# A change to a kernel

A Trainium2 kernel in raw Bass. Each change is traced through the code before it is run; then its result is given, and at the end why.

## The inputs

From the reference program:

~~~python
kernel_name = 'mk_lm_tower_d1_tok_ids512_r4_e1dd5a'
~~~

The reference program's inputs, by name, type and shape:

~~~text
x: int32 [16, 256]
L0_tok_pos_table: float32 [512, 128]
L0_tok_nest_table: float32 [16, 128]
L0_tok_seg_table: float32 [8, 128]
L0_tok_W: float32 [384, 128]
L0_attn_w_qkv: float32 [1536, 128]
L0_attn_w_out: float32 [128, 512]
L0_attn_b_out: float32 [128]
L0_attn_proj: float32 [64, 64]
L0_ffn_Wg: float32 [128, 8]
L0_ffn_bg: float32 [8]
L0_ffn_W1: float32 [8, 128, 512]
L0_ffn_b1: float32 [8, 512]
L0_ffn_W2: float32 [8, 512, 128]
L0_ffn_b2: float32 [8, 128]
~~~

## The kernel

This version passes the check below. Parts that the changes do not touch are left out, as marked.

~~~python
from contextlib import ExitStack
import concourse.bass as bass
from concourse import mybir
class Steps:
    def __init__(self, eng, sem):
        self.eng, self.sem, self.base, self.count = eng, sem, 0, 0
    def done(self, instruction):
        self.add(instruction)
        self.wait()
    def add(self, instruction):
        instruction.then_inc(self.sem, 1)
        self.count += 1
    def wait(self):
        self.eng.wait_ge(self.sem, self.base + self.count)
def span(start, size):
    return slice(start, start + size) if isinstance(start, int) else bass.ds(start, size)
def wait(eng, sem, count):
    if not isinstance(count, int) or count > 0:
        eng.wait_ge(sem, count)
def lm_tower_kernel(nc, x, pos_table, nest_table, seg_table, tok_w, w_qkv, w_out, b_out, proj,
# ... lines 21 to 28 left out
    AX = mybir.AxisListType
    B, S = x.shape
    P = 128
    D = tok_w.shape[1]
    SEQS = B
    TILES = B * S // P
    HEADS, DH = 8, 64
    HC = HEADS // 2
    HD = HEADS * DH
    NNEST, NSEG = nest_table.shape[0], seg_table.shape[0]
    E = w_gate.shape[1]
    E_BITS = (E - 1).bit_length()
    FF = w_one.shape[2]
    FC = FF // P
    TOP = 2
# ... lines 44 to 46 left out
    TR = SLOT * PARTS
    CHOICES = TOP * B * S
    CAP = B * S + P
    FTILES = CHOICES // P + E
# ... lines 51 to 53 left out
    ROW = D + 2 * E
    PLACES = CHOICES + E * P + EMPTIES * P
    L0, L1 = 4, SEQS - 2
    LAST = (SEQS - 2, SEQS - 1)
    HEAD_SEQS = 2
# ... lines 59 to 64 stand in the diff
        for p in range(-2, L0):
            body(p, p % 2, p // 2)
        start = step.base + step.count if step else 0
        with eng.Fori(0, (L1 - L0) // 2) as i:
            if step:
                step.base, step.count = start + i * per, 0
            for a in range(2):
                body(2 * i + L0 + a, a, i + L0 // 2)
            if step:
# ... lines 74 to 108 stand in the diff
            body(n, n % RING, n // RING, experts(n - first))
    ctx = ExitStack()
    with ctx:
        def sb(name, shape, dt=f32):
            return ctx.enter_context(nc.sbuf_tensor(name, shape, dt))
        def pb(name, shape):
            return ctx.enter_context(nc.psum_tensor(name, shape, f32))
        def sem(name):
            return ctx.enter_context(nc.semaphore(name))
        ident = sb("ident", [P, P])
        before = sb("before", [P, P], bf16)
# ... lines 120 to 131 left out
        expert_at = sb("expert_at", [P, E + 1])
        token_id = sb("token_id", [P, TILES])
        tile_id = sb("tile_id", [P, FTILES])
        pad_rows = sb("pad_rows", [P, E, ROW])
        empty_rows = sb("empty_rows", [P, EMPTIES, ROW])
        tok_rows = sb("tok_rows", [P, 3, D])
# ... lines 138 to 148 left out
        b1_rows = sb("b1_rows", [E * FC, P])
        b1_T = sb("b1_T", [P, E * FC])
        rows_T = sb("rows_T", [P, 2 * P + 2 * TR])
# ... lines 152 to 186 left out
        qT = sb("qT", [P, 2, HC, P])
# ... lines 188 to 190 left out
        oT = sb("oT", [P, 2, HC, P])
        h = sb("h", [P, TILES, D])
        stats2 = sb("stats2", [P, 2, 6])
        moments2 = sb("moments2", [P, 2, 2, 2])
        rstd2 = sb("rstd2", [P, 2, 2])
        shift2 = sb("shift2", [P, 2, 2])
        rows = sb("rows", [P, 3, 2, ROW])
# ... lines 198 to 201 left out
        below = sb("below", [P, 2, E])
        exps = sb("exps", [P, 2, E])
# ... lines 204 to 214 left out
        next_row = sb("next_row", [P, E])
        row_at = sb("row_at", [P, 2, E])
        row_id = sb("row_id", [P, 3, 2, TOP], i32)
        rows_used = sb("rows_used", [P, E])
        rows_up = sb("rows_up", [P, E], i32)
        tiles_of = sb("tiles_of", [P, E], i32)
# ... lines 221 to 230 stand in the diff
        group_f = sb("group_f", [P, FTILES // RING])
        group_experts = sb("group_experts", [P, FTILES // RING], i32)
        tile_row = sb("tile_row", [P, FTILES], i32)
        pad_at = sb("pad_at", [P, E], i32)
        spent = qkv_rows[:, :, :].rearrange("p a c -> p (a c)")
        slot_rows = spent[:, 0:RING * ROW].rearrange("p (a r) -> p a r", a=RING)
# ... lines 237 to 244 left out
        Y_TILES = 4
        y_first = sb("y_first", [P, TILES, D])
        y_second = sb("y_second", [P, TILES, D])
        ps_q = pb("ps_q", [P, HD])
        ps_k = pb("ps_k", [P, HD])
        ps_vc = pb("ps_vc", [P, HD])
        ps_qT = pb("ps_qT", [P, HD])
        ps_out = pb("ps_out", [P, 2, HD])
# ... lines 253 to 259 stand in the diff
        slots_dram = nc.dram_tensor("slots_dram", [SLOTS, ROW], f32)
        y_dram = nc.dram_tensor("y_dram", [PLACES, D], f32)
# ... lines 262 to 266 left out
        s_ffn_w = sem("ffn_weights_in")
        s_zero = sem("rows_zeroed")
        s_ident = sem("ident_made")
        s_const = sem("constants_made")
# ... lines 271 to 287 left out
        s_xh, s_xl = sem("xT_hi_ready"), sem("xT_lo_ready")
# ... lines 289 to 295 left out
        s_y, s_h2 = sem("y_done"), sem("h2_ready")
        s_mom2, s_rstd2 = sem("moments2_ready"), sem("rstd2_ready")
        s_xhat2 = sem("xhat2_ready")
        s_x2T, s_x2Tr = sem("x2T_done"), sem("x2T_ready")
        s_lg, s_lgr = sem("logits_done"), sem("logits_read")
        s_below, s_exps = sem("logits_below_top"), sem("gate_exps_ready")
        s_mask = sem("mask_ready")
        s_rank, s_rankr = sem("ranks_done"), sem("ranks_read")
# ... lines 304 to 309 stand in the diff
        s_tiles = sem("slot_tiles_known")
        s_groups = sem("group_experts_known")
        s_pad_at = sem("padding_places_known")
        s_pad = sem("padding_in_slots")
        s_slot = [sem(f"slot_rows_in{a}") for a in range(RING)]
# ... lines 315 to 319 left out
        s_placed = [sem(f"y_in_dram{a}") for a in range(RING)]
        s_back = [sem(f"y_in{c}") for c in range(TILES // Y_TILES)]
# ... lines 322 to 331 stand in the diff
            return 2 if isinstance(p, int) and p == SEQS - 1 else a
        def weighed(eng, p):
            if isinstance(p, int) and p in LAST:
                eng.wait_ge(s_last_weighed, p - LAST[0] + 1)
            else:
                wait(eng, s_weighed, p + 1)
        def load_tables(eng, r):
            eng.dma_start(nest_rows[SLOT * r:SLOT * r + NNEST, :], nest_table[:, :]).then_inc(s_emb_w, 16)
            eng.dma_start(seg_rows[SLOT * r + NNEST:SLOT * r + NNEST + NSEG, :], seg_table[:, :]).then_inc(s_emb_w, 16)
        @block.sync
        def _(sp):
            sp.dma_start(tokens[:, :], x[:, :]).then_inc(s_tok, 16)
            sp.dma_start(tok_rows[:, :, :], tok_w.rearrange("(a p) h -> p a h", p=P)).then_inc(s_emb_w, 16)
            sp.dma_start(pos_rows[:, :, :], pos_table[0:S, :].rearrange("(a p) h -> p a h", p=P)).then_inc(s_emb_w, 16)
            sp.wait_ge(s_zero, 1)
# ... lines 347 to 351 left out
            sp.wait_ge(s_ids, 1)
            sp.dma_start(ids_dram[1, :, :], segments[:, :]).then_inc(s_ids_out, 16)
            sp.wait_ge(s_ids, 2)
            sp.dma_start(ids_dram[0, :, :], nesting[:, :]).then_inc(s_ids_out, 16)
            sp.wait_ge(s_ids_out, 32)
            for first, last, done in ((0, HEAD_SEQS, s_row_head), (HEAD_SEQS, B, s_row)):
                for r in range(PARTS):
# ... lines 359 to 367 stand in the diff
            for e in range(E):
                sp.dma_start(w2_all[:, e, 0:FC * D].rearrange("p (c d) -> p c d", c=FC),
                             w_two[e, :, :].rearrange("(c p) d -> p c d", p=P)).then_inc(s_ffn_w, 16)
# ... lines 371 to 383 stand in the diff
                if live(n, FTILES) and live(n + RING, FTILES):
# ... lines 385 to 390 stand in the diff
            for c in range(TILES // Y_TILES):
                at = c * Y_TILES * P
                for k, dst in enumerate((y_first, y_second)):
                    sp.dma_start(dst[:, c * Y_TILES:c * Y_TILES + Y_TILES, :],
                                 y_dram[k * B * S + at:k * B * S + at + Y_TILES * P, :]
                                 .rearrange("(j p) d -> p j d", p=P)).then_inc(s_back[c], 16)
        @block.gpsimd
        def _(pool):
# ... lines 399 to 447 left out
            def scale_and_shift(p, a, mom, rs, sh, mom_sem, out_sem):
                pool.wait_ge(mom_sem, p + 1)
                step.done(nc.gpsimd.tensor_tensor(rs[:, a, :], mom[:, a, :, 1], ln_eps[:, :], ALU.add))
                step.done(nc.gpsimd.tensor_tensor(rs[:, a, :], rs[:, a, :], minus_half[:, :], ALU.pow))
                step.done(nc.gpsimd.tensor_tensor(sh[:, a, :], mom[:, a, :, 0], rs[:, a, :], ALU.mult))
                nc.gpsimd.tensor_tensor(sh[:, a, :], zero[:, :], sh[:, a, :], ALU.subtract).then_inc(out_sem, 1)
            def weigh(p, a):
# ... lines 455 to 470 left out
                step.done(nc.gpsimd.tensor_tensor(chosen_w[:, :, :, :], chosen[:, :, :, :],
                                                  weight[:, :, :, None].to_broadcast([P, 2, TOP, E]), ALU.mult))
                nc.gpsimd.tensor_tensor(rows[:, place_of(p, a), :, D:D + E], chosen_w[:, :, 0, :], chosen_w[:, :, 1, :],
                                        ALU.add).then_inc(s_weighed, 1)
            def scatter(p, a, first=0, last=2 * TOP):
                pool.wait_ge(s_id, p + 1)
                take_wait()
# ... lines 478 to 500 stand in the diff
                if live(n, FTILES):
                    pool.wait_ge(s_yr, n + 1)
                    take_wait()
# ... lines 504 to 509 stand in the diff
            act.dma_start(qkv_rows[:, :, :], w_qkv.rearrange("(a p) c -> p a c", p=P)).then_inc(s_att_w, 16)
            act.dma_start(out_rows[:, :], w_out[:, :]).then_inc(s_att_w, 16)
# ... lines 512 to 516 left out
            act.dma_start(gate_b[:, :], b_gate.rearrange("(o d) -> o d", o=1).to_broadcast([P, E])).then_inc(s_gate_w, 16)
            act.wait_ge(s_t1, 1)
            nc.scalar.activation(rows_T[:, :], ps_q[:, 0:2 * P + 2 * TR], ACT.Copy).then_inc(s_t1c, 1)
            act.wait_ge(s_t1, 2)
            nc.scalar.activation(proj_T[:, :], ps_k[:, 0:P], ACT.Copy).then_inc(s_t1c, 1)
            act.wait_ge(s_t1, 3)
            nc.scalar.activation(out_w[:, :, :], ps_qT[:, :], ACT.Copy).then_inc(s_hi, 1)
# ... lines 524 to 548 left out
            def context_copy(t, a):
                act.wait_ge(s_c, t + 1)
                nc.scalar.activation(context[0:DH, a, :, 0, :], ps_ctx[0:DH], ACT.Copy)
                nc.scalar.activation(context[DH:P, a, :, 1, :], ps_ctx[DH:P], ACT.Copy).then_inc(s_cr, 1)
            def oT_copy(t, a):
                act.wait_ge(s_oT, t + 1)
                nc.scalar.activation(oT[:, a, :, :], ps_oy[:, :], ACT.Copy).then_inc(s_oTr, 1)
            def x2T_copy(p, a):
                act.wait_ge(s_x2T, p + 1)
                nc.scalar.activation(x2T[:, a, :], ps_ln[:, 0:S], ACT.Copy).then_inc(s_x2Tr, 1)
            def normalize(p, a, rs, sh, dst, rstd_sem, out_sem):
                act.wait_ge(rstd_sem, p + 1)
                for k in range(2):
# ... lines 562 to 567 stand in the diff
                    if j == 1 and live(p - 2):
                        x2T_copy(p - 2, a)
                    if live(p):
                        context_copy(t, j)
                    if live(t - 1, TILES):
                        oT_copy(t - 1, 1 - j)
                    if live(t + 1, TILES):
                        q_exp(t + 1, 1 - j)
                    if j == 0 and live(p + 1):
                        xT_high(p + 1, 1 - a)
# ... lines 578 to 603 stand in the diff
                    act.wait_ge(s_sT, n + 2)
                    nc.scalar.activation(sT[:, (a + 1) % 2, :], ps_slot[:, 0:P], ACT.Copy).then_inc(s_sTr, 1)
                if live(n, FTILES):
                    act.wait_ge(s_up[0], n + 1)
                    wait(act, s_down, n - 1)
# ... lines 609 to 612 left out
                if live(n - 2, FTILES):
                    b = (a - 2) % RING
                    act.wait_ge(s_yb, n - 1)
                    if live(n - 2 - RING, FTILES):
# ... lines 617 to 622 stand in the diff
                act.dma_start(out.rearrange("b s d -> (b s) d")[c * Y_TILES * P:(c + 1) * Y_TILES * P, :]
                              .rearrange("(j p) d -> p j d", p=P),
                              y_first[:, c * Y_TILES:c * Y_TILES + Y_TILES, :]).then_inc(s_out, 16)
            act.wait_ge(s_out, 16 * TILES // Y_TILES)
        @block.vector
        def _(dve):
# ... lines 629 to 634 left out
            nc.vector.tensor_scalar(segments[:, :], seg_int[:, :], float(NNEST), None, ALU.add).then_inc(s_ids, 1)
# ... lines 636 to 675 left out
            def stats_of(p, st):
                for j in range(2):
                    last = nc.vector.bn_stats(st[:, j, :], h[:, span(2 * p + j, 1), :].rearrange("p o d -> p (o d)"))
                step.add(last)
            def moments_of(a, st, mom, out_sem):
                for j in range(2):
                    last = nc.vector.bn_aggr(mom[:, a, j, :], st[:, j, :])
                last.then_inc(out_sem, 1)
# ... lines 684 to 713 left out
            def residual(t):
                dve.wait_ge(s_y, t + 1)
                at = h[:, span(t, 1), :].rearrange("p o d -> p (o d)")
                nc.vector.tensor_tensor(at, ps_oy[:, 0:D], at, ALU.add).then_inc(s_h2, 1)
            def read_logits(p):
                dve.wait_ge(s_lg, p + 1)
                nc.vector.tensor_tensor(logits[:, :, :], ps_ln[:, 0:2 * E].rearrange("p (j e) -> p j e", j=2),
                                        gate_b[:, None, :].to_broadcast([P, 2, E]), ALU.add).then_inc(s_lgr, 1)
            def find_top():
                for j in range(2):
                    last = nc.vector.max(top[:, j, :], logits[:, j, :])
                step.add(last)
            def find_top_ids():
                for j in range(2):
                    last = nc.vector.max_index(top_id[:, j, :], top[:, j, :], logits[:, j, :])
                step.add(last)
            def below_top():
                nc.vector.tensor_tensor(below[:, :, :], top[:, :, :], top[:, :, 0:1].to_broadcast([P, 2, E]),
                                        ALU.subtract).then_inc(s_below, 1)
            def choose(p):
                weighed(dve, p - 1)
                step.done(nc.vector.tensor_tensor(
                    chosen[:, :, :, :], expert_id[:, None, None, :].to_broadcast([P, 2, TOP, E]),
                    top_id[:, :, 0:TOP, None].to_broadcast([P, 2, TOP, E]), ALU.is_equal))
                nc.vector.tensor_tensor(mask[:, :, :], chosen[:, :, 0, :], chosen[:, :, 1, :], ALU.add)\
                    .then_inc(s_mask, 1)
            def read_ranks(p):
                dve.wait_ge(s_rank, p + 1)
                step.add(nc.vector.tensor_tensor(row_at[:, :, :], ps_ln[:, 0:2 * E].rearrange("p (j e) -> p j e", j=2),
                                                 next_row[:, None, :].to_broadcast([P, 2, E]), ALU.add))
            def move_next_row():
                nc.vector.tensor_tensor(next_row[:, :], ps_ln[:, 2 * E:3 * E], next_row[:, :], ALU.add)\
                    .then_inc(s_rankr, 1)
            def rows_of_choices():
                step.add(nc.vector.tensor_tensor(chosen_at[:, :, :, :], chosen[:, :, :, :],
                                                 row_at[:, :, None, :].to_broadcast([P, 2, TOP, E]), ALU.mult))
            def give_rows(p, a):
                nc.vector.tensor_reduce(row_id[:, place_of(p, a), :, :], chosen_at[:, :, :, :], AX.X, ALU.max).then_inc(s_id, 1)
# ... lines 752 to 839 left out
            def weigh_last(p, a):
                dve.wait_ge(s_exps, p + 1)
# ... lines 842 to 846 left out
                step.done(nc.vector.tensor_tensor(last_weight[:, :, 1], last_weight[:, :, 0], exps[:, :, 1], ALU.mult))
                nc.vector.scalar_tensor_tensor(rows[:, place_of(p, a), :, D + E:ROW], chosen[:, :, 1, :], float(B * S),
                                               token_id[:, 2 * p:2 * p + 2, None].to_broadcast([P, 2, E]),
                                               ALU.mult, ALU.add)
                step.done(nc.vector.tensor_tensor(last_chosen_w[:, :, :, :], chosen[:, :, :, :],
# ... lines 852 to 898 stand in the diff
            def slot_tile(n, a, i, experts):
                if live(n, FTILES):
                    dve.wait_ge(s_up[1], n + 1)
                    wait(dve, s_down, n - 1)
                    for c in BLOCKS[1]:
                        at = (c - BLOCKS[1][0]) * P
# ... lines 905 to 912 left out
                if live(n + 1, FTILES):
                    wait(dve, s_yb, n - 1)
                    nc.vector.tensor_copy(w2_tile[:, (a + 1) % 3, :], w2_all[:, :, :].rearrange("p e d -> p (e d)")
                                          [:, bass.ds(experts[1] * ((FC + 1) * D), (FC + 1) * D)]).then_inc(s_w2, 1)
                if live(n + 2, FTILES):
                    nc.vector.tensor_copy(w1_tile[:, (a + 2) % 3, :], w1_all[:, bass.ds(experts[2] * FF, FF)])\
                        .then_inc(s_w1, 1)
                if live(n - 1, FTILES):
                    dve.wait_ge(s_down, n)
# ... lines 922 to 927 stand in the diff
                dve.wait_ge(s_back[c], 16 * TOP)
                step.done(nc.vector.tensor_tensor(y_first[:, at, :], y_first[:, at, :], y_second[:, at, :], ALU.add))
                nc.vector.tensor_tensor(y_first[:, at, :], y_first[:, at, :], h[:, at, :], ALU.add).then_inc(s_tot, 1)
        @block.tensor
        def _(pe):
            pe.wait_ge(s_ident, 1)
            pe.wait_ge(s_emb_w, 16 * EMB_DMAS)
# ... lines 935 to 938 left out
            nc.tensor.transpose(ps_q[:, 2 * P + TR:2 * P + 2 * TR], seg_rows[:, :], ident[0:TR, 0:TR]).then_inc(s_t1, 1)
            pe.wait_ge(s_att_w, 16 * ATT_DMAS)
# ... lines 941 to 964 left out
            def warm_up(count, ps):
                for _ in range(count):
                    nc.tensor.matmul(ps, part_ones[:, :], row_of[:, 0:HD], start=True, stop=True)
# ... lines 968 to 1011 left out
            def out_product(t, a):
# ... lines 1013 to 1015 left out
                for c in range(HC):
                    at = c % 2 * 2 * (DH + 1)
# ... lines 1018 to 1020 left out
            def o_transpose(t, a):
                pe.wait_ge(s_or, t + 1)
                wait(pe, s_h2, t)
                for c in range(HC):
                    last = nc.tensor.transpose(ps_oy[:, c * P:c * P + P], heads_out[:, a, c * P:c * P + P], idn)
                last.then_inc(s_oT, 1)
            def y_product(t, a):
                pe.wait_ge(s_oTr, t + 1)
                nc.tensor.matmul(ps_oy[:, 0:D], part_ones[:, :], table[:, 1, :], start=True, stop=False)
                for c in range(HC):
                    last = nc.tensor.matmul(ps_oy[:, 0:D], oT[:, a, c, :], out_w[:, c, :], start=False, stop=(c == HC - 1))
                last.then_inc(s_y, 1)
            def x2_transpose(p, a):
# ... lines 1034 to 1041 left out
            def gate_product(p, a):
                pe.wait_ge(s_x2Tr, p + 1)
                if live(p + 4):
                    pe.wait_ge(s_h, p + 5)
                for j in range(2):
                    last = nc.tensor.matmul(ps_ln[:, j * E:j * E + E], x2T[:, a, j * P:j * P + P], gate_w[:, :],
                                            start=True, stop=True)
                last.then_inc(s_lg, 1)
            def rank_product(p):
# ... lines 1051 to 1057 left out
            def sequence(p, a, half):
                for j in range(2):
# ... lines 1060 to 1070 left out
                        context_product(t, j)
                    if j == 1 and live(p + 2):
                        embed(p + 2, a)
                    if j == 0 and live(p - 3):
                        rank_product(p - 3)
                    if live(t - 1, TILES):
                        o_transpose(t - 1, 1 - j)
                    if more:
                        k_product(t + 1, na, nj)
                    if j == 1 and live(p - 2):
                        gate_product(p - 2, a)
# ... lines 1082 to 1088 left out
                    if live(t - 1, TILES):
                        y_product(t - 1, 1 - j)
# ... lines 1091 to 1100 stand in the diff
                    pe.wait_ge(s_slot[b], 16 * (i + 1 if b == a + 1 else i + 2))
                    wait(pe, s_sTr, n + 1)
                    nc.tensor.transpose(ps_slot[:, 0:P], slot_rows[:, b, 0:D], idn).then_inc(s_sT, 1)
                if live(n, FTILES):
                    pe.wait_ge(s_sTr, n + 1)
                    pe.wait_ge(s_w1, n + 1)
                    for half in range(2):
                        wait(pe, s_hid[half], n - 1)
                        for c in BLOCKS[half]:
                            at = (c - BLOCKS[half][0]) * P
# ... lines 1111 to 1118 stand in the diff
                        pe.wait_ge(s_hid[half], n)
                    pe.wait_ge(s_w2, n)
                    wait(pe, s_yb, n - 2)
                    for c in range(FC):
# ... lines 1123 to 1128 stand in the diff
        'L0_ffn_W2', 'L0_ffn_b2']
_OUT = (16, 256, 128)
def kernel(**inputs):
# ... lines 1132 to 1145 left out
~~~

## The check

Each version is built for the chip and then run in the instruction-level simulator with its race detector on. The run must end, and the outputs must be finite and agree with the reference within bounds. A version can fail by a data race, a semaphore race, a deadlock, NaN or inf, wrong values, a read of memory that it has not written, or a refusal by the build. The simulator fills memory that was never written with NaN and refuses most reads of bytes that still belong to an earlier tile. The race detector takes semaphore waits and drains, with what follows from them, as order. Queue order serves between TensorE's matmuls and transposes, except in the row-tile case below; on another engine it does not order a compute instruction's write after an earlier compute instruction's read, whatever the distance. It also counts as data races, when nothing orders them, two engines on one PSUM bank and 32-partition quadrant, reads included; two matmuls from different row tiles of one tiling mode into one bank and quadrant; and two Pool instructions in which different Q7 cores both read or both write the same 16 partitions, the cores being counted from each operand's start partition. A wait on an engine's compute instruction covers its earlier compute instructions. Most reads of SBUF or PSUM bytes last written under another tensor's name are refused, padding included.

## Change 1, to the kernel above

~~~diff
--- before.py
+++ after.py
@@ -59,6 +59,10 @@
     RING = 6
     DIGITS = RING + 2
     assert DIGITS * E_BITS <= 24
+    EARLY_SEQS = L1 - 2
+    EARLY = 4 * RING
+    LATER = FTILES - EARLY
+    assert TOP * EARLY_SEQS * S // P - E + 1 >= EARLY
     def live(n, count=SEQS):
         return not isinstance(n, int) or 0 <= n < count
     def sequences(eng, step, body, per=None):
@@ -74,35 +78,48 @@
                 assert step.count == per, step.count
         if step:
             step.base, step.count = start + per * ((L1 - L0) // 2), 0
-        for p in range(L1, SEQS + 3):
+        for p in range(L1, SEQS):
             body(p, p % 2, p // 2)
+    def load_experts(eng, groups, group):
+        if groups is None:
+            return lambda at: None
+        word = eng.value_load(groups[0:1, span(group, 1)], min_val=0, max_val=E ** DIGITS - 1)
+        taken = {}
+        def taken_out(at):
+            if at not in taken:
+                taken[at] = eng.snap((word >> (E_BITS * at)) & (E - 1))
+            return taken[at]
+        def experts(at):
+            return [taken_out(k) if 0 <= k < DIGITS else None for k in range(at, at + 3)]
+        return experts
+    class EarlyTiles:
+        def __init__(self, eng, body, groups=None, known=None):
+            self.eng, self.body, self.groups, self.known = eng, body, groups, known
+            self.next, self.experts = -2, None
+        def run(self, count):
+            for n in range(self.next, self.next + count):
+                if n == EARLY - 2 and self.known is not None:
+                    self.eng.wait_ge(self.known, 2)
+                if n == -2 or n == EARLY - 2 or (n > 0 and n % RING == 0):
+                    self.experts = load_experts(self.eng, self.groups, max(n, 0) // RING)
+                self.body(n, n % RING, n // RING, self.experts(n - max(n, 0) // RING * RING))
+            self.next += count
+        def rest(self):
+            self.run(EARLY - self.next)
     def slot_tiles(eng, body, step=None, per=None, groups=None):
         def load(group):
-            if groups is None:
-                return lambda at: None
-            word = eng.value_load(groups[0:1, span(group, 1)], min_val=0, max_val=E ** DIGITS - 1)
-            taken = {}
-            def taken_out(at):
-                if at not in taken:
-                    taken[at] = eng.snap((word >> (E_BITS * at)) & (E - 1))
-                return taken[at]
-            def experts(at):
-                return [taken_out(k) if 0 <= k < DIGITS else None for k in range(at, at + 3)]
-            return experts
-        experts = load(0)
-        for n in range(-2, RING):
-            body(n, n % RING, n // RING, experts(n))
+            return load_experts(eng, groups, group)
         start = step.base + step.count if step else 0
-        with eng.Fori(1, FTILES // RING - 1) as i:
+        with eng.Fori(EARLY // RING, FTILES // RING - 1) as i:
             experts = load(i)
             if step:
-                step.base, step.count = start + (i - 1) * per, 0
+                step.base, step.count = start + (i - EARLY // RING) * per, 0
             for a in range(RING):
                 body(i * RING + a, a, i, experts(a))
             if step:
                 assert step.count == per, step.count
         if step:
-            step.base, step.count = start + per * (FTILES // RING - 2), 0
+            step.base, step.count = start + per * (FTILES // RING - 1 - EARLY // RING), 0
         first = FTILES - RING
         experts = load(FTILES // RING - 1)
         for n in range(first, FTILES + 2):
@@ -221,10 +238,14 @@
         tiles_to = sb("tiles_to", [P, E])
         shift_at = sb("shift_at", [P, E + 1])
         shift_by = sb("shift_by", [P, E])
-        past = qT[:, :, :, :].rearrange("p a c t -> p (a c t)")[:, 0:FTILES * E].rearrange("p (n e) -> p n e", e=E)
-        past_by = oT[:, :, :, :].rearrange("p a c t -> p (a c t)")[:, 0:FTILES * E].rearrange("p (n e) -> p n e", e=E)
-        expert_f = sb("expert_f", [P, FTILES])
-        first_f = sb("first_f", [P, FTILES])
+        past = tok_rows[:, :, :].rearrange("p a d -> p (a d)")[:, 0:LATER * E].rearrange("p (n e) -> p n e", e=E)
+        past_by = rows_T[:, 0:LATER * E].rearrange("p (n e) -> p n e", e=E)
+        taken_to = sb("taken_to", [P, E])
+        taken = sb("taken", [P, E])
+        later_at = sb("later_at", [P, E + 1])
+        later_row = sb("later_row", [P, LATER])
+        expert_f = sb("expert_f", [P, LATER])
+        first_f = sb("first_f", [P, LATER])
         tile_expert = sb("tile_expert", [P, FTILES + RING])
         digit = sb("digit", [P, RING])
         digits = sb("digits", [P, FTILES // RING, RING])
@@ -253,7 +274,8 @@
         ps_oy = pb("ps_oy", [P, HD])
         ps_ln = pb("ps_ln", [P, HD])
         ps_ctx = ps_vc[:, 0:HC * (DH + 1)].rearrange("p (c d) -> p c d", c=HC)
-        ps_slot, ps_y = ps_ln, (ps_oy, ps_vc)
+        ps_slot, ps_y = ps_qT, (ps_oy, ps_vc)
+        ps_b1 = ps_q[:, 0:E * FC]
         BLOCKS = (range(FC - 1), range(FC - 1, FC))
         ps_up = ((ps_q[:, :], ps_k[:, :]), (ps_out[:, 0, :], ps_out[:, 1, :]))
         ids_dram = nc.dram_tensor("ids_dram", [2, B, S], bf16)
@@ -304,6 +326,8 @@
         s_id = sem("row_ids_ready")
         s_weighed, s_last_weighed = sem("weights_ready"), sem("last_weights_ready")
         s_slots = [sem(f"rows_in_slots{a}") for a in range(2)]
+        s_late = [sem(f"late_rows_in_slots{a}") for a in range(2)]
+        s_b1_w = sem("b1_rows_in")
         s_w1, s_w2 = sem("w1_of_tile_ready"), sem("w2_of_tile_ready")
         s_b1, s_b1r = sem("b1_transposed"), sem("b1_ready")
         s_empty = sem("empty_rows_in_slots")
@@ -322,10 +346,10 @@
         s_tot = sem("total_ready")
         s_out = sem("out_written")
         block = ctx.enter_context(nc.Block())
-        EMB_DMAS, ATT_DMAS, FFN_DMAS, GATE_DMAS = 8, 4, E + 3, 2
-        def pad(eng, half):
+        EMB_DMAS, ATT_DMAS, FFN_DMAS, GATE_DMAS = 8, 4, E + 2, 2
+        def pad(eng):
             eng.wait_ge(s_pad_at, 1)
-            for e in range(half, E, 2):
+            for e in range(E):
                 at = eng.value_load(pad_at[0:1, e:e + 1], min_val=0, max_val=EMPTY - P)
                 eng.dma_start(slots_dram[bass.ds(at, P), :], pad_rows[:, e, :]).then_inc(s_pad, 16)
         def place_of(p, a):
@@ -359,9 +383,9 @@
                     sp.dma_start(row_of[SLOT * r:SLOT * r + SLOT, first * S:last * S],
                                  ids_dram[:, first:last, :].rearrange("(k o) b s -> k o (b s)", o=1)
                                  .to_broadcast([2, SLOT // 2, (last - first) * S])).then_inc(done, 16)
+            sp.dma_start(b1_rows[:, :], b_one.rearrange("e (c p) -> (e c) p", p=P))\
+                .then_inc(s_b1_w, 16)
             sp.dma_start(w1_all[:, :].rearrange("p (e f) -> p e f", e=E), w_one.rearrange("e d f -> d e f"))\
-                .then_inc(s_ffn_w, 16)
-            sp.dma_start(b1_rows[:, :], b_one.rearrange("e (c p) -> (e c) p", p=P))\
                 .then_inc(s_ffn_w, 16)
             sp.dma_start(w2_all[:, :, FC * D:], b_two.rearrange("(o e) d -> o e d", o=1).to_broadcast([P, E, D]))\
                 .then_inc(s_ffn_w, 16)
@@ -371,13 +395,10 @@
             sp.wait_ge(s_const, 1)
             sp.dma_start(slots_dram[EMPTY:SLOTS, :].rearrange("(n p) r -> p n r", p=P), empty_rows[:, :, :])\
                 .then_inc(s_empty, 16)
-            pad(sp, 0)
             sp.wait_ge(s_tiles, 1)
             firsts = [sp.value_load(tile_row[0:1, n:n + 1], min_val=0, max_val=SLOTS - P) for n in range(RING)]
-            sp.wait_ge(s_pad, 16 * E)
-            sp.wait_ge(s_empty, 16)
             for a in range(2):
-                sp.wait_ge(s_slots[a], 16 * 2 * TOP * SEQS // 2)
+                sp.wait_ge(s_slots[a], 16 * 2 * TOP * EARLY_SEQS // 2)
             for n in range(RING):
                 sp.dma_start(slot_rows[:, n, :], slots_dram[bass.ds(firsts[n], P), :]).then_inc(s_slot[n], 16)
             def load_ahead(n, a, i, experts):
@@ -385,6 +406,16 @@
                     sp.wait_ge(s_meta, n + 1)
                     at = sp.value_load(tile_row[0:1, span(n + RING, 1)], min_val=0, max_val=SLOTS - P)
                     sp.dma_start(slot_rows[:, a, :], slots_dram[bass.ds(at, P), :]).then_inc(s_slot[a], 16)
+            early = EarlyTiles(sp, load_ahead)
+            early.run(2 + RING)
+            pad(sp)
+            early.run(EARLY - 2 * RING)
+            sp.wait_ge(s_tiles, 2)
+            sp.wait_ge(s_pad, 16 * E)
+            sp.wait_ge(s_empty, 16)
+            for a in range(2):
+                sp.wait_ge(s_late[a], 16 * 2 * TOP * (SEQS - EARLY_SEQS) // 2)
+            early.rest()
             slot_tiles(sp, load_ahead)
             for a in range(RING):
                 sp.wait_ge(s_placed[a], 16 * FTILES // RING)
@@ -478,23 +509,16 @@
                 for j, k in [(n // TOP, n % TOP) for n in range(first, last)]:
                     nc.gpsimd.indirect_dma_start(
                         slots_dram[:, :], bass.IndirectOffsetOnAxis(row_id[:, place_of(p, a), j, k:k + 1], 0),
-                        rows[:, place_of(p, a), j, :], None).then_inc(s_slots[a], 16)
+                        rows[:, place_of(p, a), j, :], None)\
+                        .then_inc(s_late[a] if isinstance(p, int) and p >= EARLY_SEQS else s_slots[a], 16)
             def sequence(p, a, half):
                 if live(p - 3):
-                    if isinstance(p, int) and p - 3 in LAST:
-                        pool.wait_ge(s_last_weighed, p - 3 - LAST[0] + 1)
-                    else:
-                        weigh(p - 3, 1 - a)
-                        pool.wait_ge(s_weighed, p - 2)
-                    if isinstance(p, int) and p == SEQS:
-                        scatter(p - 3, 1 - a, last=1)
-                        scale_and_shift(p - 1, 1 - a, moments2, rstd2, shift2, s_mom2, s_rstd2)
-                        scatter(p - 3, 1 - a, first=1)
-                    else:
-                        scatter(p - 3, 1 - a)
+                    weigh(p - 3, 1 - a)
+                    pool.wait_ge(s_weighed, p - 2)
+                    scatter(p - 3, 1 - a)
                 if live(p + 2):
                     scale_and_shift(p + 2, a, moments, rstd, shift, s_mom, s_rstd)
-                if live(p - 1) and not (isinstance(p, int) and p == SEQS):
+                if live(p - 1):
                     scale_and_shift(p - 1, 1 - a, moments2, rstd2, shift2, s_mom2, s_rstd2)
             sequences(pool, step, sequence, 34)
             def place_y(n, a, i, experts):
@@ -504,6 +528,20 @@
                     nc.gpsimd.indirect_dma_start(
                         y_dram[:, :], bass.IndirectOffsetOnAxis(place[:, a, :], 0),
                         y[:, a, :], None).then_inc(s_placed[a], 16)
+            early = EarlyTiles(pool, place_y)
+            q = SEQS - 3
+            weigh(q, q % 2)
+            pool.wait_ge(s_weighed, q + 1)
+            scatter(q, q % 2, last=1)
+            scale_and_shift(SEQS - 1, 1, moments2, rstd2, shift2, s_mom2, s_rstd2)
+            scatter(q, q % 2, first=1)
+            early.run(3)
+            pool.wait_ge(s_last_weighed, 1)
+            scatter(SEQS - 2, 0)
+            early.run(2)
+            pool.wait_ge(s_last_weighed, 2)
+            scatter(SEQS - 1, 1)
+            early.rest()
             slot_tiles(pool, place_y, step, RING)
         @block.scalar
         def _(act):
@@ -562,6 +600,12 @@
                     last = nc.scalar.activation(dst(k), h[:, span(2 * p + k, 1), :].rearrange("p o d -> p (o d)"),
                                                 ACT.Identity, bias=sh[:, a, k:k + 1], scale=rs[:, a, k:k + 1])
                 last.then_inc(out_sem, 1)
+            def normalize_second(p, a):
+                normalize(p, a, rstd2, shift2, lambda k: rows[:, place_of(p, a), k, 0:D], s_rstd2, s_xhat2)
+            def exps_of(p):
+                act.wait_ge(s_below, p + 1)
+                weighed(act, p - 1)
+                nc.scalar.activation(exps[:, :, :], below[:, :, :], ACT.Exp).then_inc(s_exps, 1)
             def sequence(p, a, half):
                 for j in range(2):
                     t = 2 * p + j
@@ -578,26 +622,21 @@
                     if live(t + 1, TILES):
                         k_exp(t + 1, 1 - j)
                     if j == 0 and live(p - 2):
-                        if place_of(p - 2, a) == a:
-                            wait(act, s_slots[a], 16 * 2 * TOP * (half - 1))
-                        normalize(p - 2, a, rstd2, shift2, lambda k: rows[:, place_of(p - 2, a), k, 0:D], s_rstd2, s_xhat2)
+                        wait(act, s_slots[a], 16 * 2 * TOP * (half - 1))
+                        normalize_second(p - 2, a)
                     if live(t + 1, TILES):
                         v_copy(t + 1, 1 - j)
                     if live(t + 1, TILES):
                         qT_copy(t + 1, 1 - j)
                     if j == 1 and live(p - 2):
-                        act.wait_ge(s_below, p - 1)
-                        weighed(act, p - 3)
-                        nc.scalar.activation(exps[:, :, :], below[:, :, :], ACT.Exp).then_inc(s_exps, 1)
+                        exps_of(p - 2)
                     if j == 1 and live(p + 2):
                         wait(act, s_xT, p + 1)
                         normalize(p + 2, a, rstd, shift, lambda k: xhat[:, a, k, :], s_rstd, s_xhat)
             act.wait_ge(s_ctx0, 3)
             sequences(act, None, sequence)
-            act.wait_ge(s_const, 1)
-            pad(act, 1)
             act.wait_ge(s_b1, 1)
-            nc.scalar.activation(b1_T[:, :], ps_oy[:, 0:E * FC], ACT.Copy).then_inc(s_b1r, 1)
+            nc.scalar.activation(b1_T[:, :], ps_b1, ACT.Copy).then_inc(s_b1r, 1)
             act.wait_ge(s_b1r, 1)
             def slot_tile(n, a, i, experts):
                 if live(n + 1, FTILES):
@@ -617,6 +656,22 @@
                         act.wait_ge(s_placed[b], 16 * (i if b == a - 2 else i - 1))
                     nc.scalar.activation(y[:, b, :], y_biased[:, b % 2, :], ACT.Copy,
                                          scale=slot_w[:, b, :]).then_inc(s_yr, 1)
+            act.wait_ge(s_groups, 1)
+            early = EarlyTiles(act, slot_tile, group_experts, s_groups)
+            early.run(2)
+            oT_copy(TILES - 1, 1)
+            act.wait_ge(s_late[0], 16 * 2 * TOP)
+            normalize_second(SEQS - 2, 0)
+            early.run(1)
+            x2T_copy(SEQS - 2, 0)
+            early.run(1)
+            normalize_second(SEQS - 1, 1)
+            early.run(1)
+            exps_of(SEQS - 2)
+            x2T_copy(SEQS - 1, 1)
+            early.run(2)
+            exps_of(SEQS - 1)
+            early.rest()
             slot_tiles(act, slot_tile, groups=group_experts)
             for c in range(TILES // Y_TILES):
                 act.wait_ge(s_tot, c + 1)
@@ -852,47 +907,107 @@
                                                   last_weight[:, :, :, None].to_broadcast([P, 2, TOP, E]), ALU.mult))
                 nc.vector.tensor_tensor(rows[:, place_of(p, a), :, D:D + E], last_chosen_w[:, :, 0, :], last_chosen_w[:, :, 1, :],
                                         ALU.add).then_inc(s_last_weighed, 1)
+            def ranks(p, a):
+                read_ranks(p)
+                step.wait()
+                move_next_row()
+                rows_of_choices()
+                step.wait()
+                give_rows(p, a)
+            def gates(p):
+                read_logits(p)
+                dve.wait_ge(s_lgr, p + 1)
+                find_top()
+                step.wait()
+                find_top_ids()
+                below_top()
+                step.wait()
+                choose(p)
+            by_group = tile_expert[:, :].rearrange("p (g r) -> p g r", r=RING)
+            def shifts_of(tiles_to, starts):
+                step.done(nc.vector.scalar_tensor_tensor(shift_at[:, 1:E + 1], tiles_to[:, :], -float(P), starts[:, 1:E + 1],
+                                                         ALU.mult, ALU.add))
+                step.done(nc.vector.tensor_tensor(shift_by[:, :], shift_at[:, 1:E + 1], shift_at[:, 0:E], ALU.subtract))
+            def experts_of(tiles_to, count):
+                step.done(nc.vector.tensor_tensor(past[:, 0:count, :], tiles_to[:, None, :].to_broadcast([P, count, E]),
+                                                  tile_id[:, 0:count, None].to_broadcast([P, count, E]), ALU.is_le))
+                step.add(nc.vector.tensor_reduce(expert_f[:, 0:count], past[:, 0:count, :], AX.X, ALU.add))
+                step.done(nc.vector.tensor_tensor(past_by[:, 0:count, :], past[:, 0:count, :],
+                                                  shift_by[:, None, :].to_broadcast([P, count, E]), ALU.mult))
+                step.done(nc.vector.tensor_reduce(first_f[:, 0:count], past_by[:, 0:count, :], AX.X, ALU.add))
+            def words_of(first, last):
+                count = last - first
+                step.done(nc.vector.tensor_tensor(digits[:, 0:count, :], by_group[:, first:last, :],
+                                                  digit[:, None, :].to_broadcast([P, count, RING]), ALU.mult))
+                step.done(nc.vector.tensor_reduce(group_f[:, 0:count], digits[:, 0:count, :], AX.X, ALU.add))
+                step.done(nc.vector.scalar_tensor_tensor(group_f[:, 0:count], by_group[:, first + 1:last + 1, 0],
+                                                         float(E ** RING), group_f[:, 0:count], ALU.mult, ALU.add))
+                nc.vector.scalar_tensor_tensor(group_experts[:, first:last], by_group[:, first + 1:last + 1, 1],
+                                               float(E ** (RING + 1)), group_f[:, 0:count], ALU.mult, ALU.add)\
+                    .then_inc(s_groups, 1)
+            def early_counts():
+                step.add(nc.vector.memset(tile_expert[:, :], 0.0))
+                step.add(nc.vector.memset(shift_at[:, :], 0.0))
+                dve.wait_ge(s_rankr, EARLY_SEQS)
+                step.done(nc.vector.tensor_tensor(rows_up[:, :], next_row[:, :], expert_at[:, 0:E], ALU.subtract))
+                step.done(nc.vector.tensor_scalar(tiles_of[:, :], rows_up[:, :], P.bit_length() - 1, None,
+                                                  ALU.logical_shift_right))
+                step.done(nc.vector.tensor_tensor_scan(tiles_to[:, :], tiles_of[:, :], shift_at[:, 0:E], 0.0,
+                                                       ALU.add, ALU.add))
+                step.add(nc.vector.tensor_scalar(taken_to[:, :], tiles_to[:, :], float(EARLY), None, ALU.min))
+                shifts_of(tiles_to, expert_at)
+            def early_tiles():
+                experts_of(tiles_to, EARLY)
+                nc.vector.scalar_tensor_tensor(tile_row[:, 0:EARLY], tile_id[:, 0:EARLY], float(P), first_f[:, 0:EARLY],
+                                               ALU.mult, ALU.add).then_inc(s_tiles, 1)
+            def early_words():
+                step.done(nc.vector.tensor_scalar(tile_expert[:, 0:EARLY], expert_f[:, 0:EARLY], float(E - 1), None, ALU.min))
+                words_of(0, EARLY // RING)
+            def taken_tiles():
+                step.add(nc.vector.tensor_copy(taken[:, 0:1], taken_to[:, 0:1]))
+                step.done(nc.vector.tensor_tensor(taken[:, 1:E], taken_to[:, 1:E], taken_to[:, 0:E - 1], ALU.subtract))
+                step.add(nc.vector.tensor_copy(later_at[:, E:E + 1], expert_at[:, E:E + 1]))
+                step.add(nc.vector.tensor_scalar(shift_at[:, 0:1], taken[:, 0:1], float(P), None, ALU.mult))
+                step.done(nc.vector.scalar_tensor_tensor(later_at[:, 0:E], taken[:, :], float(P), expert_at[:, 0:E],
+                                                         ALU.mult, ALU.add))
+                step.add(nc.vector.tensor_scalar(later_row[:, :], tile_id[:, 0:LATER], float(P), shift_at[:, 0:1],
+                                                 ALU.mult, ALU.add))
+            def later_counts():
+                dve.wait_ge(s_rankr, SEQS)
+                nc.vector.tensor_copy(pad_at[:, :], next_row[:, :]).then_inc(s_pad_at, 1)
+                step.done(nc.vector.tensor_tensor(rows_used[:, :], next_row[:, :], expert_at[:, 0:E], ALU.subtract))
+                step.done(nc.vector.tensor_scalar(rows_up[:, :], rows_used[:, :], float(P - 1), None, ALU.add))
+                step.done(nc.vector.tensor_scalar(tiles_of[:, :], rows_up[:, :], P.bit_length() - 1, None,
+                                                  ALU.logical_shift_right))
+                step.add(nc.vector.memset(shift_by[:, :], 0.0))
+                step.done(nc.vector.tensor_tensor(rows_used[:, :], tiles_of[:, :], taken[:, :], ALU.subtract))
+                step.done(nc.vector.tensor_tensor_scan(tiles_to[:, :], rows_used[:, :], shift_by[:, :], 0.0,
+                                                       ALU.add, ALU.add))
+                shifts_of(tiles_to, later_at)
+            def later_tiles():
+                experts_of(tiles_to, LATER)
+                nc.vector.tensor_tensor(tile_row[:, EARLY:FTILES], first_f[:, 0:LATER], later_row[:, :], ALU.add)\
+                    .then_inc(s_tiles, 1)
+            def later_words():
+                step.done(nc.vector.tensor_scalar(tile_expert[:, EARLY:FTILES], expert_f[:, 0:LATER], float(E - 1), None,
+                                                  ALU.min))
+                dve.wait_ge(s_groups, 1)
+                words_of(EARLY // RING - 1, FTILES // RING)
             def sequence(p, a, half):
                 if isinstance(p, int) and p == -1:
                     split_weights()
                 even(p, a)
+                if isinstance(p, int) and p == L1:
+                    early_counts()
+                if isinstance(p, int) and p == L1 + 1:
+                    early_words()
                 odd(p, a)
-                if isinstance(p, int) and p - 2 in LAST:
-                    weigh_last(p - 2, a)
+                if isinstance(p, int) and p == L1:
+                    early_tiles()
             dve.wait_ge(s_row_head, 16 * PARTS)
             dve.wait_ge(s_gate_w, 16 * GATE_DMAS)
             dve.wait_ge(s_const, 1)
             sequences(dve, step, sequence, 30)
-            nc.vector.tensor_copy(pad_at[:, :], next_row[:, :]).then_inc(s_pad_at, 1)
-            step.done(nc.vector.tensor_tensor(rows_used[:, :], next_row[:, :], expert_at[:, 0:E], ALU.subtract))
-            step.done(nc.vector.tensor_scalar(rows_up[:, :], rows_used[:, :], float(P - 1), None, ALU.add))
-            step.done(nc.vector.tensor_scalar(tiles_of[:, :], rows_up[:, :], P.bit_length() - 1, None,
-                                              ALU.logical_shift_right))
-            step.add(nc.vector.memset(tile_expert[:, :], 0.0))
-            step.done(nc.vector.memset(shift_at[:, :], 0.0))
-            step.done(nc.vector.tensor_tensor_scan(tiles_to[:, :], tiles_of[:, :], shift_at[:, 0:E], 0.0, ALU.add, ALU.add))
-            step.done(nc.vector.scalar_tensor_tensor(shift_at[:, 1:E + 1], tiles_to[:, :], -float(P), expert_at[:, 1:E + 1],
-                                                     ALU.mult, ALU.add))
-            step.done(nc.vector.tensor_tensor(shift_by[:, :], shift_at[:, 1:E + 1], shift_at[:, 0:E], ALU.subtract))
-            step.done(nc.vector.tensor_tensor(past[:, :, :], tiles_to[:, None, :].to_broadcast([P, FTILES, E]),
-                                              tile_id[:, :, None].to_broadcast([P, FTILES, E]), ALU.is_le))
-            step.add(nc.vector.tensor_reduce(expert_f[:, :], past[:, :, :], AX.X, ALU.add))
-            step.done(nc.vector.tensor_tensor(past_by[:, :, :], past[:, :, :],
-                                              shift_by[:, None, :].to_broadcast([P, FTILES, E]), ALU.mult))
-            step.done(nc.vector.tensor_reduce(first_f[:, :], past_by[:, :, :], AX.X, ALU.add))
-            nc.vector.scalar_tensor_tensor(tile_row[:, :], tile_id[:, :], float(P), first_f[:, :], ALU.mult, ALU.add)
-            nc.vector.tensor_scalar(tile_expert[:, 0:FTILES], expert_f[:, :], float(E - 1), None, ALU.min)\
-                .then_inc(s_tiles, 1)
-            dve.wait_ge(s_tiles, 1)
-            by_group = tile_expert[:, :].rearrange("p (g r) -> p g r", r=RING)
-            groups = FTILES // RING
-            step.done(nc.vector.tensor_tensor(digits[:, :, :], by_group[:, 0:groups, :],
-                                              digit[:, None, :].to_broadcast([P, groups, RING]), ALU.mult))
-            step.done(nc.vector.tensor_reduce(group_f[:, :], digits[:, :, :], AX.X, ALU.add))
-            step.done(nc.vector.scalar_tensor_tensor(group_f[:, :], by_group[:, 1:1 + groups, 0], float(E ** RING),
-                                                     group_f[:, :], ALU.mult, ALU.add))
-            nc.vector.scalar_tensor_tensor(group_experts[:, :], by_group[:, 1:1 + groups, 1], float(E ** (RING + 1)),
-                                           group_f[:, :], ALU.mult, ALU.add).then_inc(s_groups, 1)
             dve.wait_ge(s_groups, 1)
             dve.wait_ge(s_ffn_w, 16 * FFN_DMAS)
             dve.wait_ge(s_b1r, 1)
@@ -922,6 +1037,33 @@
                     wait(dve, s_yr, n - 2)
                     nc.vector.tensor_tensor(y_biased[:, (a - 1) % 2, :], ps_y[(a - 1) % 2][:, 0:D],
                                             w2_tile[:, (a - 1) % 3, FC * D:], ALU.add).then_inc(s_yb, 1)
+            early = EarlyTiles(dve, slot_tile, group_experts, s_groups)
+            early.run(2)
+            ranks(SEQS - 3, 1)
+            early.run(1)
+            residual(TILES - 1)
+            dve.wait_ge(s_h2, TILES)
+            stats_of(SEQS - 1, stats2)
+            step.wait()
+            moments_of(1, stats2, moments2, s_mom2)
+            early.run(1)
+            gates(SEQS - 2)
+            early.run(1)
+            ranks(SEQS - 2, 0)
+            weigh_last(SEQS - 2, 0)
+            early.run(1)
+            gates(SEQS - 1)
+            early.run(1)
+            ranks(SEQS - 1, 1)
+            weigh_last(SEQS - 1, 1)
+            taken_tiles()
+            early.run(1)
+            later_counts()
+            early.run(1)
+            later_tiles()
+            early.run(1)
+            later_words()
+            early.rest()
             slot_tiles(dve, slot_tile, groups=group_experts)
             for c in range(TILES // Y_TILES):
                 at = slice(c * Y_TILES, c * Y_TILES + Y_TILES)
@@ -1091,10 +1233,6 @@
                     if j == 0 and live(p - 2):
                         x2_transpose(p - 2, a)
             sequences(pe, None, sequence)
-            pe.wait_ge(s_groups, 1)
-            pe.wait_ge(s_ffn_w, 16 * FFN_DMAS)
-            nc.tensor.transpose(ps_oy[:, 0:E * FC], b1_rows[:, :], ident[0:E * FC, 0:E * FC]).then_inc(s_b1, 1)
-            warm_up(12, ps_qT[:, :])
             def slot_tile(n, a, i, experts):
                 if live(n + 1, FTILES):
                     b = (a + 1) % RING
@@ -1111,8 +1249,6 @@
                             last = nc.tensor.matmul(ps_up[a % 2][half][:, at:at + P], w1_tile[:, a % 3, c * P:c * P + P],
                                                     sT[:, a % 2, :], start=True, stop=True)
                         last.then_inc(s_up[half], 1)
-                if isinstance(n, int) and -1 <= n < 1:
-                    warm_up(2, ps_qT[:, :])
                 if live(n - 1, FTILES):
                     b = (a - 1) % 2
                     for half in range(2):
@@ -1123,6 +1259,27 @@
                         last = nc.tensor.matmul(ps_y[b][:, 0:D], hT[:, b, c, :], w2_tile[:, (a - 1) % 3, c * D:c * D + D],
                                                 start=(c == 0), stop=(c == FC - 1))
                     last.then_inc(s_down, 1)
+            pe.wait_ge(s_b1_w, 16)
+            nc.tensor.transpose(ps_b1, b1_rows[:, :], ident[0:E * FC, 0:E * FC]).then_inc(s_b1, 1)
+            early = EarlyTiles(pe, slot_tile)
+            early.run(2)
+            pe.wait_ge(s_b1r, 1)
+            rank_product(SEQS - 3)
+            o_transpose(TILES - 1, 1)
+            early.run(1)
+            y_product(TILES - 1, 1)
+            x2_transpose(SEQS - 2, 0)
+            pe.wait_ge(s_h2, TILES)
+            early.run(1)
+            gate_product(SEQS - 2, 0)
+            early.run(1)
+            rank_product(SEQS - 2)
+            x2_transpose(SEQS - 1, 1)
+            early.run(1)
+            gate_product(SEQS - 1, 1)
+            early.run(1)
+            rank_product(SEQS - 1)
+            early.rest()
             slot_tiles(pe, slot_tile)
 _INS = ['x', 'L0_tok_pos_table', 'L0_tok_nest_table', 'L0_tok_seg_table', 'L0_tok_W', 'L0_attn_w_qkv',
         'L0_attn_w_out', 'L0_attn_b_out', 'L0_attn_proj', 'L0_ffn_Wg', 'L0_ffn_bg', 'L0_ffn_W1', 'L0_ffn_b1',
~~~

### Trace

1. Hunks in order.
- Constants. `_OUT = (16, 256, 128)` gives SEQS 16, S 256, TILES 32, L1 14, EARLY_SEQS 12, EARLY 24.
- `sequences` now ends at p = 15; `EarlyTiles` runs n = -2..23 unrolled; `slot_tiles` starts at group 4.
- `past` moves onto `tok_rows`, `past_by` onto `rows_T`; new small tensors.
- `ps_slot` becomes `ps_qT`; `ps_b1` is `ps_q[:, 0:E * FC]`.
- New semaphores `s_late`, `s_b1_w`; FFN_DMAS is E + 2; `pad` covers all experts.
- SP: slot loads start after 12 scattered sequences; pad and the late waits come later.
- Pool, ACT, DVE, PE: the old tail p = 16..18 is interleaved by hand with early slot tiles; DVE builds the tile tables twice.

2. Sizes. `top[:, :, 0:1].to_broadcast([P, 2, E])` on a `max` result points to E = 8: E_BITS 3, 8·3 = 24 passes the assert. CHOICES 8192, FTILES 72, LATER 48. New assert: 2·12·256/128 − 8 + 1 = 41 ≥ 24. `past` needs 384 elements and `tok_rows` holds 3·128 = 384. `rows_T` holds 256 + 2·TR; `SLOT` and `PARTS` are left out. The views keep the tensor names, and both are written before being read in `experts_of`.

3. Counts. FFN DMAs: w1, b2, E w2 loads = E + 2, agreeing. `s_slots[a]`: sequences 0..11, six per parity, 64 each = 384 = 16·2·2·12/2. `s_late[a]`: 12, 14 and 13, 15, 128 each, matching SP. ACT's last `s_slots` wait, p = 14 or 15, is 64·(7−1) = 384, reachable. Sequence 14 overwrites `rows[:, 0]` after `act.wait_ge(s_late[0], 64)`, which is sequence 12's scatter. The counts close.

4. `slot_rows` lies on `qkv_rows`, and SP's first load waits only for `s_tiles` ≥ 1 and `s_slots`. `early_tiles` runs on DVE after `odd(14)`. PE still runs `k_product(t + 1, ...)` at p = 15, j = 0. Whether those products read `qkv_rows` or the copies made by `split_weights()` is in lines left out.

5. `ps_slot` on `ps_qT`. PE's first slot transpose (n = -2) waits `s_slot` and `wait(pe, s_sTr, -1)`, which is skipped. ACT's last `qT_copy(31)` reads that bank at p = 15, j = 0. PE's `y_product(30)` at p = 15, j = 1 waits `s_oTr` ≥ 31, from `oT_copy(30)`, issued on ACT at j = 1, after that copy. A wait covers earlier ACT instructions, so this bank is free.

6. `ps_b1` on `ps_q`. The last reader is DVE's `subtract_max(31)` at p = 15; ACT's `q_exp(31)` at p = 15, j = 0, waits for it and is also before `oT_copy(30)`; the same wait closes it. The up product of n = 0 writes `ps_q` after `pe.wait_ge(s_b1r, 1)`. Ordered.

7. `ps_oy` is now shared by attention and `ps_y[0]`. PE order: `o_transpose(31)`, tile n = 0 (no down product), `y_product(31)`, `x2_transpose(14)`, `pe.wait_ge(s_h2, TILES)`, then n = 1, whose down product has b = 0. The wait on 32 follows `residual(31)`, the last reader. For `ps_vc`, the n = 2 down product follows `o_transpose(31)`, which waited `s_or` ≥ 32; that increment's source is left out.

8. `ps_ln` in the tail. `rank_product(13)`, `x2_transpose(14)`, `gate_product(14)`, `rank_product(14)`, `x2_transpose(15)`, and so on. `gate_product` waits `s_x2Tr`. The waits of the other two are left out; in the loop `rank_product(p - 3)` likewise precedes `x2_transpose(p - 2)`.

9. Deadlock in the tail? PE `y_product(31)` needs ACT `oT_copy(31)`, which needs PE `o_transpose(31)`, issued earlier. DVE `residual(31)` follows DVE n = 0, which waits `s_up[1]` ≥ 1 from PE n = 0, before `y_product(31)`. PE `x2_transpose(14)` needs `normalize_second(14)`, which ACT issues before its n = 0. `normalize_second(15)` follows ACT n = 1 and needs Pool's `scale_and_shift(15)`, which needs DVE `moments_of`, before DVE n = 1. Pool `place_y(0)` needs `s_yr` ≥ 1 from ACT n = 2, which follows. `scatter(14)` needs `weigh_last(14)`, which needs `exps_of(14)` after ACT n = 2 and `gates(14)` after DVE n = 1. `place_y(1)`, `place_y(2)` need ACT n = 3, 4, preceding `exps_of(15)`. No cycle appears.

10. SP waits. `early.run(8)` covers n = -2..5, then `pad` waits `s_pad_at`, from `later_counts` after DVE n = 5 (runs 2+1·6 = n up to 5). By then SP has loaded tiles 0..11, enough. `early.run(12)` covers n = 6..17, loading tiles up to 23. From n = 18 the loads are later tiles, behind `s_tiles` ≥ 2, `s_pad`, `s_empty`, `s_late`. Early tiles are full tiles of rows of sequences 0..11; late scatters land at higher rows, and the pad rows start at the final `next_row`.

11. Same-engine hazards on DVE. The removed code had `dve.wait_ge(s_tiles, 1)`. `early_tiles` ends with an increment of `s_tiles` reading `first_f`; the later overwrite in `later_tiles` comes after many `step.wait()` calls on later instructions, which cover it. `early_words` reads `expert_f`, covered by `step.done`. In `taken_tiles`, `later_row` is computed from the pointer scalar `shift_at[:, 0:1]`, whose write precedes the `step.done` on `later_at`. `shifts_of` then writes only columns 1..E. In `later_counts`, `memset(shift_by)` and the rewrite of `rows_used` follow waited steps; `tiles_to` is rewritten after waits. `ranks`: `move_next_row` writes `next_row` after `step.wait()` on `read_ranks`. `gates`: `below_top` has only read overlap with `find_top_ids`.

12. `next_row` in `early_counts`. It runs after `even(14)` and waits `s_rankr` ≥ 12. Which half issues `move_next_row(p - 3)` is left out. If `even(14)` issues sequence 11's, the wait fits exactly. The next `move_next_row` comes after `step.done` waits.

13. `group_experts[:, 3]` is written twice. `later_words` overwrites it after DVE n = 7. Sequencer loads so far: group 0 at n = -2, group 1 at n = 6. Group 3 is loaded at n = 18 by ACT, and the wait `self.eng.wait_ge(self.known, 2)` comes only at n = 22. Is ACT's n = 18 load ordered after the rewrite? ACT n = 18 waits `s_down` ≥ 17 in earlier trips, from PE down products that wait `s_w2` increments DVE issued at n ≥ 8, after `later_words`. That covers it. For DVE's own load at n = 18, its waits `s_down`, `s_up` follow from PE waits on its later `s_w1`/`s_w2` increments, so the order follows too. Group 2 is not rewritten (columns 3:12).

14. Values. At n = 22 and 23 `experts(4)`, `experts(5)` reach digits 6, 7, tiles 24, 25, from the reloaded word. Later shift: row = tile·P + taken0·P + Σ shift_by, with `shift_at[0]` = taken0·P, telescoping to `later_at[e]` + (tile − tiles_to[e−1])·P. This assumes `expert_at[0]` = 0, as the old formula did. Past the end it reaches `expert_at[E]`, with at most 8 empty tiles as before. Step counts: `Fori(4, 11)` base and final base agree; Pool's early `take_wait` calls are added before `start` is read.

15. Weighing. No printed line gives a certain fault. The riskiest new accesses are the down product into `ps_oy`, closed by `pe.wait_ge(s_h2, TILES)`, and the rewrite of `group_experts[:, 3]`, closed through `s_w2`. The early load onto `qkv_rows` rests on lines left out. The forecast is a pass, with a data race as the likeliest alternative.

Verdict before the run: it passes the check (chance of passing: 62 in 100).

### Result

The version passed the check. It also gave the right result on a Trainium2 chip.

## Why change 1 passed

A near version failed with a data race:

~~~text
PsumBankConflict: PSUM bank conflict (core 0): DVE READ(ps_ln) and the earlier Activation READ(ps_ln) both use PSUM bank 7, partitions 0-31, and nothing orders them: the earlier instruction is Activation instruction #65 and engine DVE is only synchronized with Activation instructions through #61.
Prior Instruction I-1746 : ACT Activation wait:S[b1_transposed]>=1 out=[dt.float32@b1_T_set:[[32, 128], [1, 32]]] in=[dt.float32@ps_ln_set+256:[[512, 128], [1, 32]], 0, 1, 0] func=ActivationFunctionType.Copy  update:S[b1_ready]++1
[cut]
~~~

From that version to this one:

~~~diff
--- before.py
+++ after.py
@@ -276,5 +276,5 @@
         ps_ctx = ps_vc[:, 0:HC * (DH + 1)].rearrange("p (c d) -> p c d", c=HC)
         ps_slot, ps_y = ps_qT, (ps_oy, ps_vc)
-        ps_b1 = ps_ln[:, 2 * P:2 * P + E * FC]
+        ps_b1 = ps_q[:, 0:E * FC]
         BLOCKS = (range(FC - 1), range(FC - 1, FC))
         ps_up = ((ps_q[:, :], ps_k[:, :]), (ps_out[:, 0, :], ps_out[:, 1, :]))
@@ -625,7 +625,4 @@
                         wait(act, s_slots[a], 16 * 2 * TOP * (half - 1))
                         normalize_second(p - 2, a)
-                    if j == 0 and isinstance(p, int) and p == 2:
-                        act.wait_ge(s_b1, 1)
-                        nc.scalar.activation(b1_T[:, :], ps_b1, ACT.Copy).then_inc(s_b1r, 1)
                     if live(t + 1, TILES):
                         v_copy(t + 1, 1 - j)
@@ -639,4 +636,6 @@
             act.wait_ge(s_ctx0, 3)
             sequences(act, None, sequence)
+            act.wait_ge(s_b1, 1)
+            nc.scalar.activation(b1_T[:, :], ps_b1, ACT.Copy).then_inc(s_b1r, 1)
             act.wait_ge(s_b1r, 1)
             def slot_tile(n, a, i, experts):
@@ -1217,7 +1216,4 @@
                     if j == 0 and live(p - 3):
                         rank_product(p - 3)
-                    if j == 0 and isinstance(p, int) and p == 2:
-                        pe.wait_ge(s_b1_w, 16)
-                        nc.tensor.transpose(ps_b1, b1_rows[:, :], ident[0:E * FC, 0:E * FC]).then_inc(s_b1, 1)
                     if live(t - 1, TILES):
                         o_transpose(t - 1, 1 - j)
@@ -1264,6 +1260,9 @@
                                                 start=(c == 0), stop=(c == FC - 1))
                     last.then_inc(s_down, 1)
+            pe.wait_ge(s_b1_w, 16)
+            nc.tensor.transpose(ps_b1, b1_rows[:, :], ident[0:E * FC, 0:E * FC]).then_inc(s_b1, 1)
             early = EarlyTiles(pe, slot_tile)
             early.run(2)
+            pe.wait_ge(s_b1r, 1)
             rank_product(SEQS - 3)
             o_transpose(TILES - 1, 1)
~~~

The most fragile place is the PSUM home of the transposed `b1_rows`. The deciding rule is in the Trainium skill, "PSUM — Partial Sum Buffer": two engines on one bank and quadrant collide, read against read and disjoint columns included. The message applies the same rule.

The near version set `ps_b1 = ps_ln[:, 2 * P:2 * P + E * FC]` and copied it out at `p == 2`. I-1746 is that copy: `ps_ln_set+256`, 32 columns, bank 7. Its `s_b1r` increment was awaited only after the sequences, so DVE, synchronized through Activation #61, read the bank unordered against #65. The DVE read is not named. It is likely one in left-out lines, since `read_logits` follows `x2T_copy` through `s_x2Tr` and `s_lg`.

Here `ps_b1 = ps_q[:, 0:E * FC]`, and transpose and copy follow `sequences`. Before the transpose, `y_product(30)` waited `s_oTr` ≥ 31 from `oT_copy(30)`, which covers ACT's earlier `q_exp(31)` and so what that had waited for, DVE's `subtract_max(31)`, the last reader of `ps_q`. After the copy, `pe.wait_ge(s_b1r, 1)` holds back the n = 0 up product, the next writer through `ps_up[0][0]`. DVE also waits `s_b1r` before its slot tiles. The near version lacked that PE wait too, but its `ps_b1` was on `ps_ln`; no version with `ps_b1` on `ps_q` and without the wait is shown.

The trace in hindsight. Step 6 decided it, closing both sides of `ps_b1` on `ps_q`; step 15 ranked other accesses above it.

Step 13 is false in one number: "waits `s_down` ≥ 17 in earlier trips". The load precedes the n = 18 body, so the last wait is n = 17's `s_down` ≥ 16. That follows `s_w2` ≥ 16 from DVE n = 14, still after `later_words`, so the order holds.

Step 5 misplaces PE's first slot transpose at n = -2. `if live(n + 1, FTILES):` first holds at n = -1, where `wait(pe, s_sTr, n + 1)` asks for 0, not -1. The wait is skipped all the same, so the step's conclusion is unchanged.

Steps 4, 8 and 12, the `s_or` source in step 7, the banks read by `qT_copy` and `subtract_max` in steps 5 and 6, and `expert_at[0]` = 0 in step 14 rested on left-out lines. The pass settles these for the race detector and the tested inputs.

To carry over. When a one-off PSUM result borrows spare columns of a bank, check every other engine's access to that whole bank, reads included, for a wait chain both before the write and after the copy out. Disjoint columns give no protection.
